# A change to a kernel

A Trainium2 kernel in Tile for eight cores. Each change is traced through the code before it is run; then its result is given, and at the end why.

## The inputs

From the reference program:

~~~python
kernel_name = 'mk_adj_resnorm_d4_adj_r2_82d9f9'
~~~

The reference program's inputs, by name, type and shape, before any split over the cores:

~~~text
x: bfloat16 [4096, 64]
adj: bfloat16 [4096, 4096]
L0_gnn_weight: bfloat16 [64, 64]
L0_gnn_bias: bfloat16 [64]
L1_gnn_W1: bfloat16 [64, 64]
L1_gnn_wih1: bfloat16 [192, 64]
L1_gnn_whh1: bfloat16 [192, 64]
L1_gnn_bih1: bfloat16 [192]
L1_gnn_bhh1: bfloat16 [192]
L1_gnn_W2: bfloat16 [64, 64]
L1_gnn_wih2: bfloat16 [192, 64]
L1_gnn_whh2: bfloat16 [192, 64]
L1_gnn_bih2: bfloat16 [192]
L1_gnn_bhh2: bfloat16 [192]
L2_gnn_W: bfloat16 [64, 64]
L3_gnn_W: bfloat16 [64, 128]
~~~

## The kernel

This version passes the check below.

~~~python
import ml_dtypes
import numpy as np
import concourse.bass as bass
import concourse.tile as tile
from concourse import mybir
DT = mybir.dt
ALU = mybir.AluOpType
AF = mybir.ActivationFunctionType
AX = mybir.AxisListType
ET = mybir.EngineType
NB = 8
CUT = 100.0
EPS = 1e-5
def input_shard_spec():
    return {"adj": (("core_a", "core_b", "hbm"), None)}
def kernel(tc, ins, outs):
    nc = tc.nc
    bf, f32, i16 = DT.bfloat16, DT.float32, DT.int16
    x, adj = ins["x"], ins["adj"]
    out = outs[0]
    pe = nc.tensor
    eye = np.eye(128, dtype=np.float32)
    tri = np.zeros((128, 128), dtype=np.float32)
    for p in range(128):
        tri[p, :p] = -128.0
    cen = np.kron(np.eye(2), np.eye(64) - 1.0 / 64.0).astype(np.float32)
    consts_np = np.concatenate(
        [eye, tri, np.full((128, 128), -128.0, np.float32), -128.0 * eye, cen], axis=1
    ).astype(ml_dtypes.bfloat16)
    consts_d = nc.inline_tensor(consts_np, name="consts_np")
    with (
        tc.sbuf_pool(name="big", bufs=1) as big,
        tc.sbuf_pool(name="l0", bufs=3) as l0,
        tc.sbuf_pool(name="lw", bufs=2) as lw,
        tc.psum_pool(name="ps", bufs=1) as psp,
    ):
        banks = [psp.tile([128, 512], f32, name=f"bank{i}") for i in range(8)]
        consts = big.tile([128, 640], bf, name="consts")
        nc.scalar.dma_start(out=consts[:], in_=consts_d[:])
        ident = consts[:, 0:128]
        triw = consts[:, 128:256]
        onesw = consts[:, 256:384]
        m128 = consts[:, 384:512]
        cenw = consts[:, 512:640]
        xall = big.tile([128, NB, 256], bf, name="xall")
        adjr = [big.tile([128, 4, 512], bf, name=f"adjr{a}") for a in range(NB)]
        adjv = adj[:, :].rearrange("(p q) c -> p q c", q=4)
        sync_order = tc.manual_schedule(engines={ET.SP})
        sync_order.__enter__()
        for a in reversed(range(NB)):
            nc.sync.dma_start(out=adjr[a][:], in_=adjv[:, :, 512 * a : 512 * a + 512])
            if a == NB - 2:
                nc.sync.dma_start(out=xall[:], in_=x[:, :].rearrange("(a p t) f -> p a (t f)", a=NB, p=128))
        xown = big.tile([128, 4, 64], bf, name="xown")
        pid = nc.gpsimd.partition_id()
        nc.gpsimd.dma_start(
            out=xown[:], in_=x[bass.ds(pid * 512, 512), :].rearrange("(p t) f -> p t f", t=4)
        )
        zt = big.tile([128, 512], bf, name="zt")
        nc.vector.memset(zt[:], 0.0)
        ones64 = big.tile([128, 64], bf, name="ones64")
        nc.vector.memset(ones64[:], 1.0)
        ones2 = big.tile([2, 128], bf, name="ones2")
        nc.vector.memset(ones2[:], 1.0)
        epst = big.tile([128, 1], f32, name="epst")
        nc.vector.memset(epst[:], EPS)
        gath = [[big.tile([128, NB, 128], bf, name=f"gath{k}{c}") for c in range(2)] for k in range(5)]
        adjT = [big.tile([128, 4, 512], bf, name=f"adjT{a}") for a in range(NB)]
        def bd_load(name, n, src):
            t = big.tile([128, n, 128], bf, name=name)
            nc.gpsimd.memset(t[:], 0.0)
            for h in range(2):
                s = slice(64 * h, 64 * h + 64)
                nc.sync.dma_start(out=t[s, :, s], in_=src)
            return t
        one = lambda w: w[:, :].unsqueeze(1)
        w0 = bd_load("w0", 1, one(ins["L0_gnn_weight"]))
        b0 = big.tile([128, 1], bf, name="b0")
        for h in range(2):
            nc.sync.dma_start(
                out=b0[64 * h : 64 * h + 64, :], in_=ins["L0_gnn_bias"][:].rearrange("(f o) -> f o", o=1)
            )
        gru_in = []
        for k in (1, 2):
            wd = bd_load(f"W{k}", 1, one(ins[f"L1_gnn_W{k}"]))
            wih = bd_load(f"wih{k}", 3, ins[f"L1_gnn_wih{k}"][:, :].rearrange("(g o) f -> o g f", g=3))
            whh = bd_load(f"whh{k}", 3, ins[f"L1_gnn_whh{k}"][:, :].rearrange("(g o) f -> o g f", g=3))
            bt = big.tile([2, 4, 2, 64], bf, name=f"bt{k}")
            nc.gpsimd.memset(bt[:], 0.0)
            bi = ins[f"L1_gnn_bih{k}"][:].rearrange("(o g f) -> o g f", o=1, g=3)
            bh = ins[f"L1_gnn_bhh{k}"][:].rearrange("(o g f) -> o g f", o=1, g=3)
            for h in range(2):
                nc.sync.dma_start(out=bt[0:1, 0:3, h, :], in_=bi)
                nc.sync.dma_start(out=bt[1:2, 0:2, h, :], in_=bh[:, 0:2, :])
                nc.sync.dma_start(out=bt[1:2, 3, h, :], in_=bh[:, 2, :])
            gru_in.append((wd, wih, whh, bt))
        w2 = bd_load("w2", 1, one(ins["L2_gnn_W"]))
        w3 = bd_load("w3", 2, ins["L3_gnn_W"][:, :].rearrange("o (s f) -> o s f", s=2))
        sync_order.__exit__(None, None, None)
        def bview(i, n):
            return banks[i][:].bitcast(bf)[:, 0:n]
        def mm(o, lhsT, rhs, start, stop):
            pe.matmul(o, lhsT=lhsT, rhs=rhs, start=start, stop=stop, skip_group_check=True)
        w02T = big.tile([128, 256], bf, name="w02T")
        w02c = big.tile([128, 256], bf, name="w02c")
        w0c, w2c = w02c[:, 0:128], w02c[:, 128:256]
        w3c = big.tile([128, 2, 128], bf, name="w3c")
        gru = []
        prep = []
        def prep_a():
            ps = bview(6, 256)
            pe.transpose(ps[:, 0:128], w0[:, 0, :], ident)
            pe.transpose(ps[:, 128:256], w2[:, 0, :], ident)
            nc.vector.tensor_copy(w02T[:], ps)
        def prep_b():
            ps = banks[7][:, 0:256]
            mm(ps[:, 0:128], w02T[:, 0:128], cenw, True, True)
            mm(ps[:, 128:256], w02T[:, 128:256], cenw, True, True)
            nc.vector.tensor_copy(w02c[:], ps)
        def prep_c():
            ps = banks[6][:, 0:256]
            mm(ps[:, 0:128], w3[:, 0, :], cenw, True, True)
            mm(ps[:, 128:256], w3[:, 1, :], cenw, True, True)
            nc.vector.tensor_tensor(w3c[:, 0, :], ps[:, 0:128], cenw, op=ALU.add)
            nc.vector.tensor_copy(w3c[:, 1, :], ps[:, 128:256])
        prep += [prep_a, prep_b, prep_c]
        for k in range(2):
            wd, wih, whh, bt = gru_in[k]
            wihT = big.tile([128, 384], bf, name=f"wihT{k}")
            wh = big.tile([128, 3, 128], bf, name=f"wh{k}")
            WT = big.tile([128, 128], bf, name=f"WT{k}")
            wi = big.tile([128, 3, 128], bf, name=f"wi{k}")
            gru.append((wi, wh, bt))
            def p1(wih=wih, wihT=wihT):
                ps = bview(7, 384)
                for g in range(3):
                    pe.transpose(ps[:, 128 * g : 128 * g + 128], wih[:, g, :], ident)
                nc.vector.tensor_copy(wihT[:], ps)
            def p2(whh=whh, wh=wh):
                ps = bview(6, 384)
                for g in range(3):
                    pe.transpose(ps[:, 128 * g : 128 * g + 128], whh[:, g, :], ident)
                nc.scalar.copy(wh[:].rearrange("p g o -> p (g o)"), ps)
            def p3(wd=wd, WT=WT):
                ps = bview(7, 128)
                pe.transpose(ps, wd[:, 0, :], ident)
                nc.vector.tensor_copy(WT[:], ps)
            def p4(WT=WT, wihT=wihT, wi=wi):
                ps = banks[6][:, 0:384]
                mm(ps, WT[:], wihT[:], True, True)
                nc.scalar.copy(wi[:].rearrange("p g o -> p (g o)"), ps)
            prep += [p1, p2, p3, p4]
        vl0 = l0.tile([128, 512], bf, name="vl")
        nc.gpsimd.memset(vl0[:], 0.0)
        nc.gpsimd.memset(vl0[0:1, :], -CUT)
        vl = {0: vl0}
        M, S2, V, W, G = {}, {}, {}, {}, {}
        agg0 = banks[5][:, 0:256]
        def tr(k, t):
            a = NB - 1 - k
            i = (2 * k + t // 2) % 3
            if t == 0:
                M[k] = l0.tile([128, 4, 512], bf, name="m")
                S2[k] = l0.tile([128, 2, 512], bf, name="s2")
                V[k] = l0.tile([128, 512], bf, name="v")
                W[k] = l0.tile([128, 4, 512], i16, name="w")
            pt = bview(i, 1024).rearrange("p (t n) -> p t n", t=2)
            for q in range(4):
                o = 256 * (q % 2) + 128 * (q // 2)
                pe.transpose(pt[:, t % 2, o : o + 128], adjr[a][:, q, t::4], ident)
            if t % 2 == 1:
                dst = adjT[a][:, t - 1 : t + 1, :]
                if t == 3 and (k == 0 or k % 4 == 3):
                    nc.vector.tensor_copy(dst, pt)
                else:
                    nc.scalar.copy(dst, pt)
        def mask(k, tp):
            a = NB - 1 - k
            m = M[k]
            nc.vector.tensor_scalar(
                m[:, 2 * tp : 2 * tp + 2, :], adjT[a][:, 2 * tp : 2 * tp + 2, :], 0.0, None, op0=ALU.not_equal
            )
            nc.vector.tensor_tensor(S2[k][:, tp, :], m[:, 2 * tp, :], m[:, 2 * tp + 1, :], op=ALU.add)
            if tp == 1:
                eng = nc.vector if k == 0 else nc.gpsimd
                eng.tensor_tensor(V[k][:], S2[k][:, 0, :], S2[k][:, 1, :], op=ALU.add)
                if k < NB - 1:
                    vl[k + 1] = l0.tile([128, 512], bf, name="vl")
                    nc.gpsimd.tensor_tensor(vl[k + 1][:], vl[k][:], V[k][:], op=ALU.add)
        def chain(k, s):
            t = 3 - s
            ch = banks[3 + k % 2][:]
            if s == 0:
                mm(ch, onesw, vl[k][:], True, False)
                mm(ch, triw, V[k][:], False, True)
            else:
                mm(ch, m128, M[k][:, t + 1, :], False, True)
            if t != 0:
                G[k, t] = l0.tile([128, 512], i16, name="g")
                nc.scalar.activation(G[k, t][:], ch, AF.Relu)
            else:
                nc.vector.scalar_tensor_tensor(W[k][:, t, :], ch, 0.0, M[k][:, t, :], op0=ALU.max, op1=ALU.mult)
        def gate(k, s):
            t = 3 - s
            if t != 0:
                nc.vector.tensor_tensor(
                    W[k][:, t, :].bitcast(bf), G[k, t][:].bitcast(bf), M[k][:, t, :], op=ALU.mult
                )
        def agg(k, s):
            t, a = 3 - s, NB - 1 - k
            for h in range(2):
                mm(
                    agg0[64 * h : 64 * h + 64, :], xall[:, a, 64 * t : 64 * t + 64],
                    W[k][:, t, 256 * h : 256 * h + 256].bitcast(bf),
                    k == 0 and s == 0, k == NB - 1 and s == 3,
                )
        order = {ET.PE, ET.Activation, ET.DVE}
        with tc.manual_schedule(engines=order):
            for _ in range(5):
                mm(banks[7][:], zt[:, 0:128], zt[:], True, True)
            for t in range(4):
                tr(0, t)
            mask(0, 0)
            mask(0, 1)
            for t in range(4):
                tr(1, t)
            mask(1, 0)
            steps = {}
            for k in range(NB):
                for s in range(4):
                    steps[4 * k + (k % 2) + 2 * s] = (k, s)
            for u in range(39):
                if u - 2 in steps:
                    agg(*steps[u - 2])
                if u in steps:
                    chain(*steps[u])
                if u - 1 in steps:
                    gate(*steps[u - 1])
                kk, t = u // 4 + 2, u % 4
                if kk < NB:
                    tr(kk, t)
                if t == 0 and kk - 1 < NB:
                    mask(kk - 1, 1)
                if t == 3 and kk < NB:
                    mask(kk, 0)
                if u >= 26 and prep:
                    prep.pop(0)()
            while prep:
                prep.pop(0)()
        PN, TF, GT, AG = (4, 6), (4, 6), (2, 3), (0, 1)
        DPS = 7
        cs = [slice(0, 128), slice(128, 256)]
        with (
            tc.collective(
                replica_groups=[list(range(8))], shared_outs=[g[:] for gg in gath for g in gg], sems=10
            ) as cc,
            tc.manual_schedule(engines={ET.PE}),
        ):
            pairs = [(a, t) for a in range(NB) for t in range(4)]
            left = list(pairs)
            def fill(n):
                for _ in range(n):
                    if left:
                        a, t = left.pop(0)
                        for h in range(2):
                            mm(
                                banks[DPS][64 * h : 64 * h + 64, 0:256], ones64[:],
                                adjT[a][:, t, 256 * h : 256 * h + 256], (a, t) == (0, 0), not left,
                            )
                    else:
                        mm(banks[5][:, 0:256], zt[:, 0:128], zt[:, 0:256], True, True)
            def pn(c):
                return banks[PN[c]][:, 0:128]
            def tf(c, i=0):
                return banks[TF[c]][:].bitcast(bf)[:, 512 + 128 * i : 640 + 128 * i]
            def gt(c, i):
                return banks[GT[c]][:, 128 * i : 128 * i + 128]
            def ag(c):
                return banks[AG[c]][:, 0:128]
            def to_feat(node, c, dst, i=0, eng=None):
                pe.transpose(tf(c, i), node, ident)
                nc.scalar.copy(dst, tf(c, i))
            def layer_norm(c, outs_):
                ss = lw.tile([128, 2], f32, name=f"ss{c}")
                for h in range(2):
                    sq = lw.tile([128, 64], bf, name=f"sq{c}{h}")
                    v = pn(c)[:, 64 * h : 64 * h + 64]
                    nc.scalar.activation(sq[:], v, AF.Square, accum_out=ss[:, h : h + 1])
                sd = lw.tile([128, 2], f32, name=f"sd{c}")
                nc.scalar.activation(sd[:], ss[:], AF.Sqrt, bias=epst[:], scale=1.0 / 64.0)
                rs = lw.tile([128, 2], f32, name=f"rs{c}")
                nc.vector.reciprocal(rs[:], sd[:])
                pv = pn(c).rearrange("p (h f) -> p h f", h=2)
                for o, ex in outs_:
                    sc = rs
                    if ex is not None:
                        sc = lw.tile([128, 2], f32, name=f"rse{c}")
                        nc.vector.tensor_tensor(sc[:], rs[:], ex, op=ALU.mult)
                    nc.vector.tensor_tensor(
                        o.rearrange("p (h f) -> p h f", h=2), pv,
                        sc[:].unsqueeze(2).to_broadcast([128, 2, 64]), op=ALU.mult,
                    )
            def send(k, c, payload):
                cc.remote_dma_broadcast_einops(
                    gath[k][c][:], payload, remote_sem=cc.sems[2 * k + c], repeat="R p f -> S p R f"
                )
            def recv(k):
                for c in range(2):
                    cc.wait_inc(cc.sems[2 * k + c], 16, acquire=[gath[k][c][:]])
            def spmm(k, p, c, start, stop):
                for a in range(NB):
                    for t in range(2):
                        for h in range(2):
                            mm(
                                ag(c)[64 * h : 64 * h + 64, :], gath[k][p][:, a, 64 * t : 64 * t + 64],
                                adjT[a][:, 2 * p + t, 256 * h + 128 * c : 256 * h + 128 * c + 128],
                                start and (a, t) == (0, 0), stop and (a, t) == (NB - 1, 1),
                            )
            def node(name):
                return big.tile([128, 2, 128], bf, name=name)
            def feat(name):
                return big.tile([128, 256], bf, name=name)
            xoT = feat("xoT")
            xown2 = xown[:].rearrange("p (c h) f -> p c (h f)", c=2)
            for c in range(2):
                pe.transpose(tf(c), xown2[:, c, :], ident)
                nc.vector.tensor_scalar(xoT[:, cs[c]], tf(c), b0[:], None, op0=ALU.add)
            agg0s = feat("agg0s")
            for c in range(2):
                (nc.scalar.mul if c else nc.vector.tensor_scalar_mul)(
                    agg0s[:, cs[c]], agg0[:, cs[c]], float(2.0 ** (127 - CUT))
                )
            x1, x1T = node("x1"), feat("x1T")
            for c in range(2):
                mm(pn(c), xoT[:, cs[c]], cenw, True, False)
                mm(pn(c), agg0s[:, cs[c]], w0c, False, True)
            for c in range(2):
                layer_norm(c, [(x1[:, c, :], None)])
                send(0, c, x1[:, c, :])
            recv(0)
            fill(9)
            for c in range(2):
                to_feat(x1[:, c, :], c, x1T[:, cs[c]])
            def gru_pre(k, c, hT):
                wi, wh, bt = gru[k]
                for i in range(4):
                    mm(gt(c, i), bt[:, i, :, :].rearrange("o h f -> o (h f)"), ones2[:], i == 0, False)
                    if i != 2:
                        mm(gt(c, i), wh[:, min(i, 2), :], hT[:, cs[c]], False, i == 3)
            def gru_post(k, c, hT):
                wi, wh, bt = gru[k]
                ags = lw.tile([128, 128], bf, name=f"ags{c}")
                nc.vector.tensor_copy(ags[:], ag(c))
                for i in (0, 2, 1):
                    mm(gt(c, i), wi[:, i, :], ags[:], False, True)
                r = lw.tile([128, 128], f32, name=f"r{c}")
                nc.scalar.activation(r[:], gt(c, 0), AF.Sigmoid)
                z = lw.tile([128, 128], bf, name=f"z{c}")
                nc.scalar.activation(z[:], gt(c, 1), AF.Sigmoid)
                omz = lw.tile([128, 128], bf, name=f"omz{c}")
                nc.scalar.activation(omz[:], gt(c, 1), AF.Sigmoid, scale=-1.0)
                t1 = lw.tile([128, 128], f32, name=f"t1{c}")
                nc.vector.tensor_tensor(t1[:], r[:], gt(c, 3), op=ALU.mult)
                t2 = lw.tile([128, 128], f32, name=f"t2{c}")
                nc.vector.tensor_tensor(t2[:], t1[:], gt(c, 2), op=ALU.add)
                zx = lw.tile([128, 128], bf, name=f"zx{c}")
                nc.vector.tensor_tensor(zx[:], z[:], hT[:, cs[c]], op=ALU.mult)
                n = lw.tile([128, 128], bf, name=f"n{c}")
                nc.scalar.activation(n[:], t2[:], AF.Tanh)
                t3 = lw.tile([128, 128], bf, name=f"t3{c}")
                nc.vector.tensor_tensor(t3[:], omz[:], n[:], op=ALU.mult)
                return t3, zx
            for c in range(2):
                gru_pre(0, c, x1T)
            fill(7)
            for c in range(2):
                spmm(0, 0, c, True, False)
            spmm(0, 1, 0, False, True)
            tz = [gru_post(0, 0, x1T)]
            spmm(0, 1, 1, False, True)
            tz.append(gru_post(0, 1, x1T))
            fill(4)
            h1, h1T = node("h1"), feat("h1T")
            for c in range(2):
                t3, zx = tz[c]
                mm(pn(c), zx[:], ident, True, False)
                mm(pn(c), t3[:], ident, False, True)
                nc.vector.tensor_scalar(h1[:, c, :], pn(c), 0.0, None, op0=ALU.max)
                send(1, c, h1[:, c, :])
                fill(4)
            recv(1)
            for c in range(2):
                to_feat(h1[:, c, :], c, h1T[:, cs[c]])
            for c in range(2):
                gru_pre(1, c, h1T)
            fill(len(left))
            deg = big.tile([128, 256], f32, name="deg")
            rdeg = big.tile([128, 256], f32, name="rdeg")
            dcl = big.tile([128, 256], f32, name="dcl")
            dsq = big.tile([128, 256], f32, name="dsq")
            dinv = big.tile([128, 256], f32, name="dinv")
            dinvb = big.tile([128, 256], bf, name="dinvb")
            nc.vector.tensor_scalar(deg[:], banks[DPS][:, 0:256], 1.0, None, op0=ALU.add)
            for c in range(2):
                nc.vector.reciprocal(rdeg[:, cs[c]], deg[:, cs[c]])
            nc.vector.tensor_scalar(dcl[:], rdeg[:], 0.0, 1e35, op0=ALU.max, op1=ALU.min)
            nc.scalar.activation(dsq[:], dcl[:], AF.Sqrt)
            nc.vector.scalar_tensor_tensor(dinv[:], deg[:], 0.0, dsq[:], op0=ALU.is_gt, op1=ALU.mult)
            nc.vector.tensor_copy(dinvb[:], dinv[:])
            dnode = big.tile([128, 2, 2], f32, name="dnode")
            for c in range(2):
                spmm(1, 0, c, True, False)
            spmm(1, 1, 0, False, True)
            for c in range(2):
                pe.transpose(tf(c, 1), dinvb[:, cs[c]], ident)
                nc.vector.tensor_copy(dnode[:, c, :], tf(c, 1).rearrange("p (h f) -> p h f", h=2)[:, :, 0])
            tz = [gru_post(1, 0, h1T)]
            spmm(1, 1, 1, False, True)
            tz.append(gru_post(1, 1, h1T))
            x2, y2, x2T, y2T = node("x2"), node("y2"), feat("x2T"), feat("y2T")
            for c in range(2):
                mm(pn(c), x1T[:, cs[c]], cenw, True, False)
            fill(4)
            for c in range(2):
                t3, zx = tz[c]
                hp = lw.tile([128, 128], bf, name=f"hp{c}")
                nc.vector.tensor_tensor(hp[:], t3[:], zx[:], op=ALU.add)
                hr = lw.tile([128, 128], bf, name=f"hr{c}")
                nc.vector.tensor_scalar(hr[:], hp[:], 0.0, None, op0=ALU.max)
                mm(pn(c), hr[:], cenw, False, True)
                fill(2)
            for c in range(2):
                layer_norm(c, [(y2[:, c, :], dnode[:, c, :]), (x2[:, c, :], None)])
                send(2, c, y2[:, c, :])
            recv(2)
            fill(4)
            for c in range(2):
                to_feat(y2[:, c, :], c, y2T[:, cs[c]])
                to_feat(x2[:, c, :], c, x2T[:, cs[c]], i=1)
            fill(6)
            def tail(k, scale, w):
                for c in range(2):
                    spmm(k, 0, c, k != 2, False)
                for c in range(2):
                    spmm(k, 1, c, False, True)
                    ags = lw.tile([128, 128], bf, name=f"ags{c}")
                    nc.vector.tensor_tensor(ags[:], ag(c), scale[:, cs[c]], op=ALU.mult)
                    if c == 0:
                        a0 = ags
                    else:
                        fill(1)
                    if c == 1:
                        mm(pn(0), a0[:], w, False, True)
                        fill(2)
                        mm(pn(1), ags[:], w, False, True)
                fill(6)
            for c in range(2):
                mm(ag(c), ident, y2T[:, cs[c]], True, False)
                mm(pn(c), x2T[:, cs[c]], cenw, True, False)
            tail(2, dinv, w2c)
            x3, x3T = node("x3"), feat("x3T")
            for c in range(2):
                layer_norm(c, [(x3[:, c, :], None)])
                send(3, c, x3[:, c, :])
            recv(3)
            for c in range(2):
                to_feat(x3[:, c, :], c, x3T[:, cs[c]])
            for c in range(2):
                mm(pn(c), x3T[:, cs[c]], w3c[:, 0, :], True, False)
            fill(8)
            tail(3, rdeg, w3c[:, 1, :])
            x4 = node("x4")
            for c in range(2):
                layer_norm(c, [(x4[:, c, :], None)])
                send(4, c, x4[:, c, :])
            recv(4)
            outv = out[:, :].rearrange("(a p c h) f -> c p a (h f)", a=NB, p=128, c=2)
            for c in range(2):
                (nc.scalar if c else nc.sync).dma_start(out=outv[c], in_=gath[4][c][:])
~~~

## The check

Each version is built for the chip and then run in the instruction-level simulator with its race detector on. The run must end, and the outputs must be finite and agree with the reference within bounds. A version can fail by a data race, a semaphore race, a deadlock, NaN or inf, wrong values, a read of memory that it has not written, or a refusal by the build. The simulator fills memory that was never written with NaN and refuses most reads of bytes that still belong to an earlier tile. Tile gives a tile its slot at its first write; tiles of one tag take their slots in the order in which the code first writes them, while other ready work may be reordered; a deadlock over slots is found when the kernel is built. The race detector takes semaphore waits and drains, with what follows from them, as order. Queue order serves between TensorE's matmuls and transposes, except in the row-tile case below; on another engine it does not order a compute instruction's write after an earlier compute instruction's read, whatever the distance. It also counts as data races, when nothing orders them, two engines on one PSUM bank and 32-partition quadrant, reads included; two matmuls from different row tiles of one tiling mode into one bank and quadrant; and two Pool instructions in which different Q7 cores both read or both write the same 16 partitions, the cores being counted from each operand's start partition. A wait on an engine's compute instruction covers its earlier compute instructions. Most reads of SBUF or PSUM bytes last written under another tensor's name are refused, padding included.

## Change 1, to the kernel above

~~~diff
--- before.py
+++ after.py
@@ -24,33 +24,42 @@
     for p in range(128):
         tri[p, :p] = -128.0
     cen = np.kron(np.eye(2), np.eye(64) - 1.0 / 64.0).astype(np.float32)
+    sel = np.zeros((128, 512), dtype=np.float32)
+    for row, slot in ((0, 0), (1, 1), (2, 2), (3, 0), (4, 1), (5, 3)):
+        sel[row, 128 * slot : 128 * slot + 128] = 1.0
     consts_np = np.concatenate(
-        [eye, tri, np.full((128, 128), -128.0, np.float32), -128.0 * eye, cen], axis=1
+        [eye, tri, np.full((128, 128), -128.0, np.float32), -128.0 * eye, cen, sel], axis=1
     ).astype(ml_dtypes.bfloat16)
     consts_d = nc.inline_tensor(consts_np, name="consts_np")
     with (
         tc.sbuf_pool(name="big", bufs=1) as big,
-        tc.sbuf_pool(name="l0", bufs=3) as l0,
+        tc.sbuf_pool(name="l0", bufs=5) as l0,
+        tc.sbuf_pool(name="l0g", bufs=8) as l0g,
         tc.sbuf_pool(name="lw", bufs=2) as lw,
         tc.psum_pool(name="ps", bufs=1) as psp,
     ):
         banks = [psp.tile([128, 512], f32, name=f"bank{i}") for i in range(8)]
-        consts = big.tile([128, 640], bf, name="consts")
-        nc.scalar.dma_start(out=consts[:], in_=consts_d[:])
+        consts = big.tile([128, 1152], bf, name="consts")
         ident = consts[:, 0:128]
         triw = consts[:, 128:256]
         onesw = consts[:, 256:384]
         m128 = consts[:, 384:512]
         cenw = consts[:, 512:640]
+        selw = consts[:, 640:1152]
+        nc.scalar.preload_act_table(AF.Abs_reciprocal_sqrt)
         xall = big.tile([128, NB, 256], bf, name="xall")
         adjr = [big.tile([128, 4, 512], bf, name=f"adjr{a}") for a in range(NB)]
         adjv = adj[:, :].rearrange("(p q) c -> p q c", q=4)
         sync_order = tc.manual_schedule(engines={ET.SP})
         sync_order.__enter__()
-        for a in reversed(range(NB)):
+        nc.sync.dma_start(out=consts[:, 0:512], in_=consts_d[:, 0:512])
+        def load_adj(a):
             nc.sync.dma_start(out=adjr[a][:], in_=adjv[:, :, 512 * a : 512 * a + 512])
-            if a == NB - 2:
-                nc.sync.dma_start(out=xall[:], in_=x[:, :].rearrange("(a p t) f -> p a (t f)", a=NB, p=128))
+        load_adj(7)
+        load_adj(6)
+        nc.sync.dma_start(out=consts[:, 512:1152], in_=consts_d[:, 512:1152])
+        nc.sync.dma_start(out=xall[:], in_=x[:, :].rearrange("(a p t) f -> p a (t f)", a=NB, p=128))
+        load_adj(5)
         xown = big.tile([128, 4, 64], bf, name="xown")
         pid = nc.gpsimd.partition_id()
         nc.gpsimd.dma_start(
@@ -60,8 +69,6 @@
         nc.vector.memset(zt[:], 0.0)
         ones64 = big.tile([128, 64], bf, name="ones64")
         nc.vector.memset(ones64[:], 1.0)
-        ones2 = big.tile([2, 128], bf, name="ones2")
-        nc.vector.memset(ones2[:], 1.0)
         epst = big.tile([128, 1], f32, name="epst")
         nc.vector.memset(epst[:], EPS)
         gath = [[big.tile([128, NB, 128], bf, name=f"gath{k}{c}") for c in range(2)] for k in range(5)]
@@ -75,27 +82,33 @@
             return t
         one = lambda w: w[:, :].unsqueeze(1)
         w0 = bd_load("w0", 1, one(ins["L0_gnn_weight"]))
-        b0 = big.tile([128, 1], bf, name="b0")
+        w2 = bd_load("w2", 1, one(ins["L2_gnn_W"]))
+        load_adj(4)
+        w3 = bd_load("w3", 2, ins["L3_gnn_W"][:, :].rearrange("o (s f) -> o s f", s=2))
+        b0 = big.tile([128, 1], f32, name="b0")
+        b0r = big.tile([128, 1], bf, name="b0r")
         for h in range(2):
             nc.sync.dma_start(
-                out=b0[64 * h : 64 * h + 64, :], in_=ins["L0_gnn_bias"][:].rearrange("(f o) -> f o", o=1)
+                out=b0r[64 * h : 64 * h + 64, :], in_=ins["L0_gnn_bias"][:].rearrange("(f o) -> f o", o=1)
             )
+        nc.gpsimd.tensor_copy(b0[:], b0r[:])
+        load_adj(3)
         gru_in = []
         for k in (1, 2):
-            wd = bd_load(f"W{k}", 1, one(ins[f"L1_gnn_W{k}"]))
             wih = bd_load(f"wih{k}", 3, ins[f"L1_gnn_wih{k}"][:, :].rearrange("(g o) f -> o g f", g=3))
             whh = bd_load(f"whh{k}", 3, ins[f"L1_gnn_whh{k}"][:, :].rearrange("(g o) f -> o g f", g=3))
-            bt = big.tile([2, 4, 2, 64], bf, name=f"bt{k}")
+            load_adj(4 - 2 * k)
+            wd = bd_load(f"W{k}", 1, one(ins[f"L1_gnn_W{k}"]))
+            bt = big.tile([128, 2, 64], bf, name=f"bt{k}")
             nc.gpsimd.memset(bt[:], 0.0)
-            bi = ins[f"L1_gnn_bih{k}"][:].rearrange("(o g f) -> o g f", o=1, g=3)
-            bh = ins[f"L1_gnn_bhh{k}"][:].rearrange("(o g f) -> o g f", o=1, g=3)
-            for h in range(2):
-                nc.sync.dma_start(out=bt[0:1, 0:3, h, :], in_=bi)
-                nc.sync.dma_start(out=bt[1:2, 0:2, h, :], in_=bh[:, 0:2, :])
-                nc.sync.dma_start(out=bt[1:2, 3, h, :], in_=bh[:, 2, :])
+            for i, nm in ((0, "bih"), (3, "bhh")):
+                for h in range(2):
+                    nc.sync.dma_start(
+                        out=bt[i : i + 3, h, :], in_=ins[f"L1_gnn_{nm}{k}"][:].rearrange("(g f) -> g f", g=3)
+                    )
+            if k == 1:
+                load_adj(1)
             gru_in.append((wd, wih, whh, bt))
-        w2 = bd_load("w2", 1, one(ins["L2_gnn_W"]))
-        w3 = bd_load("w3", 2, ins["L3_gnn_W"][:, :].rearrange("o (s f) -> o s f", s=2))
         sync_order.__exit__(None, None, None)
         def bview(i, n):
             return banks[i][:].bitcast(bf)[:, 0:n]
@@ -108,7 +121,7 @@
         gru = []
         prep = []
         def prep_a():
-            ps = bview(6, 256)
+            ps = bview(7, 256)
             pe.transpose(ps[:, 0:128], w0[:, 0, :], ident)
             pe.transpose(ps[:, 128:256], w2[:, 0, :], ident)
             nc.vector.tensor_copy(w02T[:], ps)
@@ -118,7 +131,7 @@
             mm(ps[:, 128:256], w02T[:, 128:256], cenw, True, True)
             nc.vector.tensor_copy(w02c[:], ps)
         def prep_c():
-            ps = banks[6][:, 0:256]
+            ps = banks[7][:, 0:256]
             mm(ps[:, 0:128], w3[:, 0, :], cenw, True, True)
             mm(ps[:, 128:256], w3[:, 1, :], cenw, True, True)
             nc.vector.tensor_tensor(w3c[:, 0, :], ps[:, 0:128], cenw, op=ALU.add)
@@ -137,7 +150,7 @@
                     pe.transpose(ps[:, 128 * g : 128 * g + 128], wih[:, g, :], ident)
                 nc.vector.tensor_copy(wihT[:], ps)
             def p2(whh=whh, wh=wh):
-                ps = bview(6, 384)
+                ps = bview(7, 384)
                 for g in range(3):
                     pe.transpose(ps[:, 128 * g : 128 * g + 128], whh[:, g, :], ident)
                 nc.scalar.copy(wh[:].rearrange("p g o -> p (g o)"), ps)
@@ -146,7 +159,7 @@
                 pe.transpose(ps, wd[:, 0, :], ident)
                 nc.vector.tensor_copy(WT[:], ps)
             def p4(WT=WT, wihT=wihT, wi=wi):
-                ps = banks[6][:, 0:384]
+                ps = banks[7][:, 0:384]
                 mm(ps, WT[:], wihT[:], True, True)
                 nc.scalar.copy(wi[:].rearrange("p g o -> p (g o)"), ps)
             prep += [p1, p2, p3, p4]
@@ -170,7 +183,7 @@
                 pe.transpose(pt[:, t % 2, o : o + 128], adjr[a][:, q, t::4], ident)
             if t % 2 == 1:
                 dst = adjT[a][:, t - 1 : t + 1, :]
-                if t == 3 and (k == 0 or k % 4 == 3):
+                if t == 3 and k % 2 == 0:
                     nc.vector.tensor_copy(dst, pt)
                 else:
                     nc.scalar.copy(dst, pt)
@@ -182,38 +195,42 @@
             )
             nc.vector.tensor_tensor(S2[k][:, tp, :], m[:, 2 * tp, :], m[:, 2 * tp + 1, :], op=ALU.add)
             if tp == 1:
-                eng = nc.vector if k == 0 else nc.gpsimd
+                eng = nc.vector if k in (0, NB - 1) else nc.gpsimd
                 eng.tensor_tensor(V[k][:], S2[k][:, 0, :], S2[k][:, 1, :], op=ALU.add)
                 if k < NB - 1:
                     vl[k + 1] = l0.tile([128, 512], bf, name="vl")
                     nc.gpsimd.tensor_tensor(vl[k + 1][:], vl[k][:], V[k][:], op=ALU.add)
-        def chain(k, s):
-            t = 3 - s
-            ch = banks[3 + k % 2][:]
-            if s == 0:
+        def chain(k, t, bank, base):
+            ch = banks[bank][:]
+            if base:
                 mm(ch, onesw, vl[k][:], True, False)
                 mm(ch, triw, V[k][:], False, True)
+                if t == 1:
+                    mm(ch, m128, S2[k][:, 1, :], False, True)
             else:
                 mm(ch, m128, M[k][:, t + 1, :], False, True)
             if t != 0:
-                G[k, t] = l0.tile([128, 512], i16, name="g")
+                G[k, t] = l0g.tile([128, 512], i16, name="g")
                 nc.scalar.activation(G[k, t][:], ch, AF.Relu)
-            else:
-                nc.vector.scalar_tensor_tensor(W[k][:, t, :], ch, 0.0, M[k][:, t, :], op0=ALU.max, op1=ALU.mult)
-        def gate(k, s):
-            t = 3 - s
+        def gate(k, t, bank):
             if t != 0:
                 nc.vector.tensor_tensor(
                     W[k][:, t, :].bitcast(bf), G[k, t][:].bitcast(bf), M[k][:, t, :], op=ALU.mult
                 )
-        def agg(k, s):
-            t, a = 3 - s, NB - 1 - k
-            for h in range(2):
-                mm(
-                    agg0[64 * h : 64 * h + 64, :], xall[:, a, 64 * t : 64 * t + 64],
-                    W[k][:, t, 256 * h : 256 * h + 256].bitcast(bf),
-                    k == 0 and s == 0, k == NB - 1 and s == 3,
+            else:
+                nc.vector.scalar_tensor_tensor(
+                    W[k][:, t, :], banks[bank][:], 0.0, M[k][:, t, :], op0=ALU.max, op1=ALU.mult
                 )
+        def agg(k):
+            a = NB - 1 - k
+            for t in reversed(range(4)):
+                for h in range(2):
+                    mm(
+                        agg0[64 * h : 64 * h + 64, :], xall[:, a, 64 * t : 64 * t + 64],
+                        W[k][:, t, 256 * h : 256 * h + 256].bitcast(bf),
+                        k == 0 and t == 3, k == NB - 1 and t == 0,
+                    )
+        CH = (3, 4, 6)
         order = {ET.PE, ET.Activation, ET.DVE}
         with tc.manual_schedule(engines=order):
             for _ in range(5):
@@ -226,16 +243,32 @@
                 tr(1, t)
             mask(1, 0)
             steps = {}
-            for k in range(NB):
-                for s in range(4):
-                    steps[4 * k + (k % 2) + 2 * s] = (k, s)
-            for u in range(39):
-                if u - 2 in steps:
-                    agg(*steps[u - 2])
-                if u in steps:
-                    chain(*steps[u])
-                if u - 1 in steps:
-                    gate(*steps[u - 1])
+            for k in range(6):
+                for i in range(4):
+                    steps[4 * k + 3 * i] = [(k, 3 - i, CH[k % 3], i == 0)]
+            b6, b7 = (3, 1), (4, 2)
+            for u, st in (
+                (24, [(6, 3, b6[0], True)]),
+                (25, [(6, 1, b6[1], True)]),
+                (27, [(6, 2, b6[0], False)]),
+                (28, [(6, 0, b6[1], False), (7, 3, b7[0], True)]),
+                (29, [(7, 1, b7[1], True)]),
+                (30, [(7, 2, b7[0], False)]),
+                (31, [(7, 0, b7[1], False)]),
+            ):
+                steps[u] = steps.get(u, []) + st
+            late = {u: [] for u in range(40)}
+            for u, st in steps.items():
+                for k, t, bank, base in st:
+                    late[u + (1 if t == 0 or u >= 24 else 2)].append((k, t, bank))
+            aggs = {4 * k + 12: k for k in range(5)} | {31: 5, 32: 6, 33: 7}
+            for u in range(34):
+                for st in steps.get(u, []):
+                    chain(*st)
+                for st in late[u]:
+                    gate(*st)
+                if u in aggs:
+                    agg(aggs[u])
                 kk, t = u // 4 + 2, u % 4
                 if kk < NB:
                     tr(kk, t)
@@ -243,10 +276,8 @@
                     mask(kk - 1, 1)
                 if t == 3 and kk < NB:
                     mask(kk, 0)
-                if u >= 26 and prep:
+                if u >= 19 and prep:
                     prep.pop(0)()
-            while prep:
-                prep.pop(0)()
         PN, TF, GT, AG = (4, 6), (4, 6), (2, 3), (0, 1)
         DPS = 7
         cs = [slice(0, 128), slice(128, 256)]
@@ -286,10 +317,8 @@
                     sq = lw.tile([128, 64], bf, name=f"sq{c}{h}")
                     v = pn(c)[:, 64 * h : 64 * h + 64]
                     nc.scalar.activation(sq[:], v, AF.Square, accum_out=ss[:, h : h + 1])
-                sd = lw.tile([128, 2], f32, name=f"sd{c}")
-                nc.scalar.activation(sd[:], ss[:], AF.Sqrt, bias=epst[:], scale=1.0 / 64.0)
                 rs = lw.tile([128, 2], f32, name=f"rs{c}")
-                nc.vector.reciprocal(rs[:], sd[:])
+                nc.scalar.activation(rs[:], ss[:], AF.Abs_reciprocal_sqrt, bias=epst[:], scale=1.0 / 64.0)
                 pv = pn(c).rearrange("p (h f) -> p h f", h=2)
                 for o, ex in outs_:
                     sc = rs
@@ -307,8 +336,8 @@
             def recv(k):
                 for c in range(2):
                     cc.wait_inc(cc.sems[2 * k + c], 16, acquire=[gath[k][c][:]])
-            def spmm(k, p, c, start, stop):
-                for a in range(NB):
+            def spmm(k, p, c, start, stop, part=range(NB)):
+                for a in part:
                     for t in range(2):
                         for h in range(2):
                             mm(
@@ -338,19 +367,20 @@
                 layer_norm(c, [(x1[:, c, :], None)])
                 send(0, c, x1[:, c, :])
             recv(0)
-            fill(9)
+            fill(6)
             for c in range(2):
                 to_feat(x1[:, c, :], c, x1T[:, cs[c]])
             def gru_pre(k, c, hT):
                 wi, wh, bt = gru[k]
-                for i in range(4):
-                    mm(gt(c, i), bt[:, i, :, :].rearrange("o h f -> o (h f)"), ones2[:], i == 0, False)
-                    if i != 2:
-                        mm(gt(c, i), wh[:, min(i, 2), :], hT[:, cs[c]], False, i == 3)
-            def gru_post(k, c, hT):
-                wi, wh, bt = gru[k]
+                mm(banks[GT[c]][:], bt[:].rearrange("o h f -> o (h f)"), selw, True, False)
+                for i in (0, 1, 3):
+                    mm(gt(c, i), wh[:, min(i, 2), :], hT[:, cs[c]], False, i == 3)
+            def evac(c):
                 ags = lw.tile([128, 128], bf, name=f"ags{c}")
                 nc.vector.tensor_copy(ags[:], ag(c))
+                return ags
+            def gru_post(k, c, hT, ags):
+                wi, wh, bt = gru[k]
                 for i in (0, 2, 1):
                     mm(gt(c, i), wi[:, i, :], ags[:], False, True)
                 r = lw.tile([128, 128], f32, name=f"r{c}")
@@ -372,13 +402,15 @@
                 return t3, zx
             for c in range(2):
                 gru_pre(0, c, x1T)
-            fill(7)
+            fill(4)
             for c in range(2):
                 spmm(0, 0, c, True, False)
             spmm(0, 1, 0, False, True)
-            tz = [gru_post(0, 0, x1T)]
-            spmm(0, 1, 1, False, True)
-            tz.append(gru_post(0, 1, x1T))
+            ags = evac(0)
+            spmm(0, 1, 1, False, False, range(0, 5))
+            tz = [gru_post(0, 0, x1T, ags)]
+            spmm(0, 1, 1, False, True, range(5, NB))
+            tz.append(gru_post(0, 1, x1T, evac(1)))
             fill(4)
             h1, h1T = node("h1"), feat("h1T")
             for c in range(2):
@@ -403,8 +435,8 @@
             nc.vector.tensor_scalar(deg[:], banks[DPS][:, 0:256], 1.0, None, op0=ALU.add)
             for c in range(2):
                 nc.vector.reciprocal(rdeg[:, cs[c]], deg[:, cs[c]])
-            nc.vector.tensor_scalar(dcl[:], rdeg[:], 0.0, 1e35, op0=ALU.max, op1=ALU.min)
-            nc.scalar.activation(dsq[:], dcl[:], AF.Sqrt)
+            nc.vector.tensor_scalar(dcl[:], deg[:], 1e-35, None, op0=ALU.max)
+            nc.scalar.activation(dsq[:], dcl[:], AF.Abs_reciprocal_sqrt)
             nc.vector.scalar_tensor_tensor(dinv[:], deg[:], 0.0, dsq[:], op0=ALU.is_gt, op1=ALU.mult)
             nc.vector.tensor_copy(dinvb[:], dinv[:])
             dnode = big.tile([128, 2, 2], f32, name="dnode")
@@ -414,9 +446,11 @@
             for c in range(2):
                 pe.transpose(tf(c, 1), dinvb[:, cs[c]], ident)
                 nc.vector.tensor_copy(dnode[:, c, :], tf(c, 1).rearrange("p (h f) -> p h f", h=2)[:, :, 0])
-            tz = [gru_post(1, 0, h1T)]
-            spmm(1, 1, 1, False, True)
-            tz.append(gru_post(1, 1, h1T))
+            ags = evac(0)
+            spmm(1, 1, 1, False, False, range(0, 5))
+            tz = [gru_post(1, 0, h1T, ags)]
+            spmm(1, 1, 1, False, True, range(5, NB))
+            tz.append(gru_post(1, 1, h1T, evac(1)))
             x2, y2, x2T, y2T = node("x2"), node("y2"), feat("x2T"), feat("y2T")
             for c in range(2):
                 mm(pn(c), x1T[:, cs[c]], cenw, True, False)
@@ -441,18 +475,15 @@
             def tail(k, scale, w):
                 for c in range(2):
                     spmm(k, 0, c, k != 2, False)
-                for c in range(2):
-                    spmm(k, 1, c, False, True)
-                    ags = lw.tile([128, 128], bf, name=f"ags{c}")
-                    nc.vector.tensor_tensor(ags[:], ag(c), scale[:, cs[c]], op=ALU.mult)
-                    if c == 0:
-                        a0 = ags
-                    else:
-                        fill(1)
-                    if c == 1:
-                        mm(pn(0), a0[:], w, False, True)
-                        fill(2)
-                        mm(pn(1), ags[:], w, False, True)
+                a = [lw.tile([128, 128], bf, name=f"ags{c}") for c in range(2)]
+                spmm(k, 1, 0, False, True)
+                nc.vector.tensor_tensor(a[0][:], ag(0), scale[:, cs[0]], op=ALU.mult)
+                spmm(k, 1, 1, False, False, range(0, 5))
+                mm(pn(0), a[0][:], w, False, True)
+                spmm(k, 1, 1, False, True, range(5, NB))
+                nc.vector.tensor_tensor(a[1][:], ag(1), scale[:, cs[1]], op=ALU.mult)
+                fill(2)
+                mm(pn(1), a[1][:], w, False, True)
                 fill(6)
             for c in range(2):
                 mm(ag(c), ident, y2T[:, cs[c]], True, False)
~~~

### Trace

1. Hunks in order.
- `sel` [128,512] is added; consts grows 640→1152 columns and loads in two pieces on SP. `l0` goes to 5 bufs, and a new pool `l0g` (tag g) has 8. An activation-table preload is added.
- `load_adj` interleaves adjr loads with weight loads. `ones2` is removed, `b0` becomes f32 via `b0r`, and `bt` becomes [128,2,64].
- prep moves from banks 6/7 to bank 7 only. The tr(t=3) copy goes to DVE for even k. V[7] is made on DVE.
- chain/gate/agg get a new schedule over banks 3, 4, 6, 1, 2. prep starts at u=19 and the flush loop is removed.
- layer_norm and the degree path use Abs_reciprocal_sqrt. spmm takes `part`; gru_pre, evac, gru_post and tail are reordered; fill counts change.

2. Adjacency loads: calls are 7, 6, 5, 4, 3, then k=1 gives `load_adj(4 - 2 * k)`=2 and `load_adj(1)`, and k=2 gives 0. All eight adjr tiles are written once. Could SP order make a cycle? For data, SP waits only on gpsimd memsets of the bd_load and bt tiles. Those memsets wait on nothing. The gpsimd copy `b0 <- b0r` needs two SP loads whose own predecessors need only earlier memsets. The traced order is acyclic.

3. Consts: 5·128+512=1152 columns, cut at 0:512 and 512:1152, so nothing is unwritten. ident, triw, onesw and m128 lie in the first piece, cenw and selw in the second. Both destinations and sources have equal shape.

4. Space in bytes per partition. big: consts 2304, xall 4096, adjr 32768, xown 512, zt 1024, ones64 128, gath 20480, adjT 32768: 94080. Weights w0, w2, w3 1024, small ones about 96, wd 512, wih 1536, whh 1536, bt 512: 99296. w02T, w02c, w3c 1536 and the two gru sets 5120: 105952. Thirteen node/feat tiles 6656 and degree tiles 5632: 118240. l0 is (4096+2048+1024+4096+1024)·5=61440, and g is 8192: 187872. lw is about 3936·2·2=15744: 203616. The Trainium skill's SBUF page leaves about 208 KiB = 212992 usable after descriptor scratch. About 9 KiB remains.

5. Chain banks. For k<6, steps are at 4k, 4k+3, 4k+6, 4k+9 on CH[k%3]. k=0 uses bank 3 at 0, 3, 6, 9, with its t=0 gate at 10; k=3 starts on bank 3 at 12. k=2 uses bank 6 at 8..17; k=5 starts there at 20, and the last gate is at 30. k=6 takes bank 3 at 24 after k=3's final gate at 22, and bank 1 at 25. Does tr still use bank 1? tr(6,2..3) has i=13%3=1 at u=18,19, and tr(7) uses 14%3=2 and 15%3=0 at 20..23. So bank 1 is evacuated by u=19 and bank 2 by 21, before k=7 takes it at 29. Bank 4 for k=7 at 28 follows k=4's gate at 26. These shared banks are tiles with tracked dependencies.

6. Chain values. t=3 is ones·vl + tri·V; t=2 adds M[3]; t=1 adds M[2]; t=0 adds M[1]. The split chains of k=6,7 start t=1 with `S2[k][:, 1, :]` = M[2]+M[3], then t=0 adds M[1]. In bank 3, t=2 at 27 adds M[3] to t=3. Sums match. The base matmul's start=True clears only its own bank, and no other group is open there.

7. Producers before consumers. mask(1,1) is at u=0 and chain 1 at 4. mask(6,1) is at 20 and chain 6 at 24. mask(7,0) is at 23 and mask(7,1) at 24 (kk-1=7<8), with chain 7 at 28. The u=25 list keeps (4,0) and adds (6,1) through `steps.get`; u=29 keeps (5,0) and adds (7,1). Nothing is overwritten.

8. Gates and aggregation. `late` puts t=0 at u+1, others at u+2 below 24 and u+1 from 24. agg(0) at 12 follows gate(0,0) at 10; agg(4) at 28 follows 26; agg(5) at 31 follows 30; agg(6) at 32 follows 29; agg(7) at 33 follows gate(7,0) at 32. `range(34)` covers 33. The start flag is on k=0,t=3 for both h. The halves occupy different quadrants, so neither clear hurts the other.

9. Slots and deadlock. M[5] is first written at u=15; M[0]'s last read is at 10. M[7] at 23 follows M[2]'s gate at 18. W[5] is first written at 22, after agg(0) at 12; W[6] at 25, after agg(1) at 16; W[7] at 29, after agg(2) at 20. vl[5] comes at u=12, after chain 0. G holds only outputs about two u apart, far below 8 slots. Every release precedes its need in the manual order.

10. prep: 3+8=11 closures against 15 iterations (u=19..33), so none remain for the deleted `while`. All use bank 7, each evacuated before the next by tracked dependencies. The warm-up matmuls there come earlier, and fill's first start=True comes later.

11. GRU biases. bt rows 0..2 are bih, 3..5 bhh, all others zero by memset. sel sends rows 0,3→slot 0, 1,4→slot 1, 2→slot 2, 5→slot 3, as the old two-row form did. The output [128,512] f32 is exactly one bank, K=128. The whole bank is set, then wh accumulates in slots 0,1,3 and wi in 0,1,2. No second start lands in the bank.

12. spmm parts 0..4 then 5..7 cover eight, with stop only at (7,1). evac(0) reads bank 0 while PE writes bank 1; gru_post writes bank 2. In tail, a[0] is written before `mm(pn(0)...)` and a[1] before pn(1). Is start=False valid for pn? Both had start=True beforehand for x2T or x3T.

13. Fill count: 6+4+4+4+4=22 pairs, leaving 10, and `fill(len(left))` finishes them before deg is read. Bank 5's dummy matmuls only begin later, after agg0 was read.

14. Norm: rs = 1/sqrt(ss/64+eps) directly, eps positive. Degree: max(deg,1e-35) gives at most about 3e17, gated by `is_gt`, so finite. rdeg is untouched. The Trainium skill warns about Rsqrt's accuracy; it does not say anything of Abs_reciprocal_sqrt or the preload call. This is unresolved by printed lines but shows no fault.

15. Other operands: the b0 copy is SBUF to SBUF on Pool, legal, all from partition 0. V[7] on DVE takes two inputs starting at partition 0. Collective sends, semaphores and acquires are unchanged.

16. Nothing followed to a failure. The riskiest new access is chain(6,1) and chain(7,1) on transpose banks 1 and 2; it is closed by the last tr use at u=19 and 21 with tracked copies. Residual doubt lies in the new activation function and space. The forecast is that the version passes.

Verdict before the run: it passes the check (chance of passing: 84 in 100).

### Result

The version passed the check.

## Why change 1 passed

A near version deadlocked:

~~~text
concourse.bass_interp.DeadlockException: Deadlock detected!
Tile m_335 (needed by I-370, InstTensorScalarPtr from kernel.py::192) is waiting for a slot of tag 'm' (without tag= or offset=, a tile's tag is its name) of pool 'l0' (bufs=3); all of that tag's slots are held by m_241, m_270, m_298.
Tile g_398 (needed by I-399, InstActivation from kernel.py::213) is waiting for a slot of tag 'g' (without tag= or offset=, a tile's tag is its name) of pool 'l0' (bufs=3); all of that tag's slots are held by g_355, g_363, g_374.
If the tiles on a line above must be live at the same time, raise bufs= for their tag or give some of them another tag.
[cut]
~~~

From that version to this one:

~~~diff
--- before.py
+++ after.py
@@ -34,5 +34,6 @@
     with (
         tc.sbuf_pool(name="big", bufs=1) as big,
-        tc.sbuf_pool(name="l0", bufs=3) as l0,
+        tc.sbuf_pool(name="l0", bufs=5) as l0,
+        tc.sbuf_pool(name="l0g", bufs=8) as l0g,
         tc.sbuf_pool(name="lw", bufs=2) as lw,
         tc.psum_pool(name="ps", bufs=1) as psp,
@@ -210,5 +211,5 @@
                 mm(ch, m128, M[k][:, t + 1, :], False, True)
             if t != 0:
-                G[k, t] = l0.tile([128, 512], i16, name="g")
+                G[k, t] = l0g.tile([128, 512], i16, name="g")
                 nc.scalar.activation(G[k, t][:], ch, AF.Relu)
         def gate(k, t, bank):
~~~

The easiest place to break was the `m` slots. `mask(k, 0)` first writes M[k] at u = 4k-5, and for k up to 5 the last read of M[j] is `gate(j, 0)` at u = 4j+10. DVE is in manual order. With three slots, M[3] at u=7 needs M[0], which is read until u=10, and that gate stands behind the mask on the same queue.

The near version's message says this: m_335, from the `tensor_scalar` of `mask`, waits while m_241, m_270 and m_298 (likely M[0], M[1], M[2]) hold all slots. The second line is likely a consequence. With DVE stopped at the end of u=7, the outputs of u=6, 7 and 8 keep g_355, g_363 and g_374, and the Relu of u=10 waits for g_398. By count of the written steps no more than three `g` tiles are live at once.

`tc.sbuf_pool(name="l0", bufs=5)` keeps it right: M[5] at u=15 takes M[0]'s slot, free after u=10, and M[7] at u=23 takes M[2]'s, free after u=18. Four would fit by count (M[4] at u=11 against M[0] at 10; not run). `l0g` with 8 gives `g` ample room. The rule, slots at first write in code order, comes from the check's text, and the message fits it.

On a chip. No chip run of this version is shown, and a pass in the simulator leaves that open.

The trace in hindsight. The forecast was right. Step 9 decided it: M[5] at u=15 against 10, M[7] at 23 against 18, W[5] at 22 against agg(0) at 12 all recount. The space total of 203616 bytes (it leaves out only the 16-byte `dnode`, which changes nothing), the 11 closures against 15 iterations and the 22 filled pairs also recount. Step 16 ranked the reuse of banks 1 and 2 as riskiest, while the near run shows the `m` slots were the tight place; step 9 had already closed them. Step 14 rested on unprinted behaviour of `Abs_reciprocal_sqrt` and `preload_act_table`; the pass settles both, and the space fit, for build and simulator only.

To carry over. When a hand-ordered software pipeline is stretched so that a tile is read more steps after its write, compare for each tag the step of the first write of tile k with the last read of tile k minus `bufs`, on the queue or queues that run them. A wait listed for a second tag may only follow from the first.
